# A change to a kernel

A Trainium2 kernel in raw Bass. Each change is traced through the code before it is run; then its result is given, and at the end why.

## The inputs

From the reference program:

~~~python
kernel_name = 'mk_gnn_resnorm_d1_gnn_r8_23a17b'
~~~

The reference program's inputs, by name, type and shape:

~~~text
x: float32 [12500, 160]
src: int32 [400000]
dst: int32 [400000]
edge_attr_4: float32 [400000, 4]
edge_attr_64: float32 [400000, 64]
node_vec1: float32 [12500, 1]
L0_gnn_lin1_ws: float32 [64, 64]
L0_gnn_lin1_wv: float32 [32, 32]
L0_gnn_fc_w1: float32 [64, 64]
L0_gnn_fc_w2: float32 [64, 224]
L0_gnn_sc_ws: float32 [64, 96]
L0_gnn_sc_wv: float32 [32, 32]
L0_gnn_lin2_ws: float32 [96, 96]
L0_gnn_lin2_wv: float32 [128, 32]
~~~

## The kernel

This version passes the check below. Parts that the changes do not touch are left out, as marked.

~~~python
from contextlib import ExitStack
import numpy as np
import concourse.bass as bass
from concourse import mybir
F32 = mybir.dt.float32
I32 = mybir.dt.int32
ALU = mybir.AluOpType
ACT = mybir.ActivationFunctionType
AX = mybir.AxisListType
ds = bass.ds
P = 128
N, E = 12500, 400000
S, V, HID = 64, 32, 64
F = S + 3 * V
SO = S + V
WN = 2 * S + 3 * V
PW = 14 * V
K4 = 4
AW = F
TW = AW - P
EPS = 1e-5
TILES = 3128
EP = TILES * P
QT = 4
QUADS = TILES // QT
W = 32
W8 = 8
CHECKS = 15
RING = 8
ROUNDS = QUADS // RING
REST = QUADS - ROUNDS * RING
GROUP = 2
PRING = 4
# ... lines 34 to 43 left out
NBLK = (N + P - 1) // P
REAL = -(-E // P)
LAST_REAL = REAL - (QUADS - 1) * QT
EARLY_QUAD = QUADS - 2
SPARE_FREE = QUADS - REST + 2
assert 0 < LAST_REAL <= QT and REST == 6 and ROUNDS == NBLK - 1
LASTN = N - (NBLK - 1) * P
CB = 4
SLOTS = 8
# ... lines 53 to 59 left out
HIGH = V * (PICK[2][0] + 5 * PICK[2][1] - 1)
assert LOW_STEP >= AW and HIGH >= V * (PICK[3][0] + 5 * PICK[3][1])
CHUNKS = K4 * F // P
CHUNKED = NBLK // CB * CB
XW = F + 1
HCHUNKS = NBLK // CB
# ... lines 66 to 75 left out
C_S = C_W * SO ** -0.5
# ... lines 77 to 108 left out
def setup_block(nc, io, m):
    with ExitStack() as ctx:
        def sb(name, shape, dt=F32):
            return ctx.enter_context(nc.sbuf_tensor(name, shape, dt))
        def sem(name):
            return ctx.enter_context(nc.semaphore(name))
# ... lines 115 to 117 left out
        assert at_left + 2 * QUADS <= (TILES - E4_FIRST) * K4
# ... lines 119 to 140 left out
        l2s = sb("l2s", [P, 3, SO])
# ... lines 142 to 145 left out
        stage_s = sb("stage_s", [S, S])
        stage_sc = sb("stage_sc", [S, SO])
        tbase = sb("tbase", [P, TILES], I32)
        qbase = sb("qbase", [P, QUADS], I32)
        qfirst = sb("qfirst", [P, QUADS], I32)
        delta = later[:, at_left:at_left + QUADS - 1]
        after = later[:, at_left + QUADS:at_left + 2 * QUADS - 2]
        ext = sb("ext", [P, 14])
        iotr = sb("iotr", [P, ROUNDS - 1], I32)
        fence = sb("fence", [P, ROUNDS - 1])
        bad = sb("bad", [P, CHECKS])
        badn = sb("badn", [1, 1])
        psl = [ctx.enter_context(nc.psum_tensor(f"psl{i}", [P, 512], F32)) for i in range(2)]
# ... lines 159 to 193 left out
        rest = N - HCHUNKS * CB * P
        done = CB * HCHUNKS
        block = ctx.enter_context(nc.Block())
        loads = [(stage_sc[:], io["sc_ws"])]
        for i in range(K4):
            r = slice(V * i, V * i + V)
            loads += [(l2s[r, :, :], io["lin2_ws"].rearrange("(q r) d -> r q d", r=V)),
                      (l2v[r, :, :], io["lin2_wv"].rearrange("(q r) d -> r q d", r=V))]
        for i in range(3):
            loads.append((scv[V * i:V * i + V, :], io["sc_wv"]))
        late = []
        for half in range(2):
            r = slice(S * half, S * half + S)
            at = 0
            for src, width in W_ORDER:
                late.append((m.fc2[r, 256 * half + at:256 * half + at + width], io["fc_w2"][:, src:src + width]))
                at += width
            late.append((m.fc1[r, r], io["fc_w1"]))
        n_w, n_fcw = 16 * len(loads), 16 * len(late)
        @block.sync
        def _(sp):
            sp.dma_start(stage_s[:], io["lin1_ws"]).then_inc(s_lin1, 16)
            for i in range(K4):
                sp.dma_start(l1v[V * i:V * i + V, :], io["lin1_wv"]).then_inc(s_lin1, 16)
            def load_x(c, width):
# ... lines 219 to 221 left out
                sp.dma_start(xa[:, c % SLOTS, 0:width], io["xaT"][:, c * CB * P:c * CB * P + width]).then_inc(s_xin[c % SLOTS], 16)
                sp.dma_start(xz[:, c % SLOTS, :], io["xzT"][:, c * P:c * P + P]).then_inc(s_xin[c % SLOTS], 16)
            def load_dst(half):
                tiles = slice(TILES // 2 * half, TILES // 2 * half + TILES // 2)
                sp.dma_start(m.dst[:, tiles], io["dstT"][:, tiles]).then_inc(s_dst[half], 16)
                sp.dma_start(tbase[:, tiles], io["tile_base"][:, tiles].to_broadcast([P, TILES // 2])).then_inc(s_dst[half], 16)
            load_x(0, CB * P)
            sp.dma_start(a_rows[:], io["aP"]).then_inc(s_a, 16)
            sp.dma_start(m.a[:], io["aT"]).then_inc(s_a, 16)
            for c in range(1, HCHUNKS):
# ... lines 232 to 236 left out
                if c == 9:
                    for j in range(QT):
                        sp.dma_start(qbase[W * j:W * j + W, :], io["quad_base"][j:j + 1, :].to_broadcast([W, QUADS])).then_inc(s_bases, 16)
                    sp.dma_start(qfirst[:], io["quad_base"][0:1, :].to_broadcast([P, QUADS])).then_inc(s_bases, 16)
            load_x(HCHUNKS, rest)
            sp.dma_start(m.e4[:, 0:E4_FIRST, :], io["e4T"][:, 0:E4_FIRST, :]).then_inc(s_edge, 16)
            sp.wait_ge(s_fc, 1)
            sp.sem_inc(s_tick, 1)
            for dst, src in late:
                sp.dma_start(dst, src).then_inc(s_fcw, 16)
# ... lines 247 to 250 left out
        def _(pool):
# ... lines 252 to 256 left out
            nc.gpsimd.iota(iotr[:], pattern=[[P, ROUNDS - 1]], base=P, channel_multiplier=0).then_inc(s_iota, 1)
            nc.gpsimd.iota(m.spare[:], pattern=[[1, 1]], base=SPARE, channel_multiplier=1).then_inc(s_iota, 1)
            for dst, src in loads:
                pool.dma_start(dst, src).then_inc(s_w, 16)
            pool.wait_ge(s_src, 16)
            for t in range(AHEAD * QT):
                nc.gpsimd.indirect_dma_start(
                    out=xg[:, t, :], out_offset=None, in_=io["xg"],
                    in_offset=bass.IndirectOffsetOnAxis(ap=m.src[:, t:t + 1], axis=0)).then_inc(s_xrow[t // QT], 16)
# ... lines 266 to 269 left out
        def _(dve):
            step = [0]
            def then(ins):
                ins.then_inc(s_dve, 1)
# ... lines 274 to 280 left out
            nc.vector.tensor_scalar(lw1[0:S, 0:S], stage_s[:], S ** -0.5, None, ALU.mult)
            for i in range(2, K4):
                r = slice(V * i, V * i + V)
                nc.vector.tensor_scalar(lw1[r, r], l1v[r, :], V ** -0.5, None, ALU.mult)
            for i in range(K4):
                r = slice(V * i, V * i + V)
                last = nc.vector.tensor_scalar(lw1z[r, r], l1v[r, :], V ** -0.5, None, ALU.mult)
            last.then_inc(s_lw, 1)
            def high_part(n, kind, c):
# ... lines 290 to 300 left out
                if blocks == CB:
                    nc.vector.tensor_scalar(out[:, CB - 1, 0:P], psr[n % 3][:, P:2 * P], scale[:, CB - 1, :], None, ALU.mult)
                nc.vector.tensor_tensor(out[:, :, P:F], psr[n % 3][:, 0:V * blocks].rearrange("p (b c) -> p b c", c=V),
                                        scale.to_broadcast([P, blocks, V]), ALU.mult).then_inc(s_highcp, 1)
            def identity():
                dve.wait_ge(s_iota, 7)
                then(nc.vector.tensor_copy(iotf[:], iot[:]))
                nc.vector.tensor_scalar(m.ident[:], iotf[:], 0.0, None, ALU.is_equal).then_inc(s_ident, 1)
                nc.vector.tensor_scalar(m.earlier[:], iotf[:], 0.0, None, ALU.is_lt)
                nc.vector.tensor_copy(m.win[:], iotw[:])
                nc.vector.tensor_copy(rowp[:], iotp[:]).then_inc(s_row, 1)
            def clear():
# ... lines 313 to 318 stand in the diff
                then(nc.vector.tensor_copy(place[:, 0:2], psp))
                nc.vector.tensor_scalar(dist[:], m.win[:], place[:, 0:1], None, ALU.subtract)
                then(nc.vector.tensor_copy(far[:], iotk[:]))
                then(nc.vector.tensor_scalar(far[:], far[:], place[:, 1:2], 1e6, ALU.not_equal, ALU.mult))
                then(nc.vector.tensor_tensor(m.shift[:], dist[:].unsqueeze(1).to_broadcast([P, K4, W]),
                                             far[:].unsqueeze(2).to_broadcast([P, K4, W]), ALU.add))
                nc.vector.tensor_scalar(m.ahalf[:], m.a[:], 0.5, None, ALU.mult)
            def axis(t, r, i):
# ... lines 327 to 333 stand in the diff
            def lin2_weights(k):
                for n, (part, to, scale) in enumerate(lin2_rows()):
                    if n // 5 != k:
                        continue
                    r, chunk = slice(V * (n % 4), V * (n % 4) + V), m.w5[:, n // 4, :]
                    if to is None:
                        nc.vector.tensor_scalar(chunk[r, 0:SO], l2s[r, part, :], scale, None, ALU.mult)
                    else:
                        nc.vector.tensor_scalar(axis(chunk[:, SO:2 * SO], r, to), l2v[r, part, :], scale, None, ALU.mult)
            def quarter(k):
                return slice(TILES // 4 * k, TILES // 4 * k + TILES // 4)
# ... lines 345 to 352 left out
            def earlier_starts():
                nc.vector.memset(m.off[:, 1, 0:1], -1e6)
                nc.vector.tensor_tensor(m.off[:, 1, 1:QUADS], qbase[:, 0:QUADS - 1], qfirst[:, 1:QUADS], ALU.subtract)
            def window_steps():
                nc.vector.tensor_tensor(delta, qfirst[:, 1:QUADS], qfirst[:, 0:QUADS - 1], ALU.subtract)
                nc.vector.tensor_tensor(fence[:], tbase[:, (2 * RING + 1) * QT:TILES:RING * QT], iotr[:], ALU.subtract)
            def quad_reach():
                then(nc.vector.tensor_tensor(after, qbase[:, 0:QUADS - 2], qfirst[:, 2:QUADS], ALU.subtract))
# ... lines 361 to 436 left out
        def _(pe):
            pe.wait_ge(s_ones, 1)
            def keep_warm(columns):
                nc.tensor.matmul(psf[:, 0:columns], ones[:], wide[:, 0:columns], start=True, stop=True)
            for n in range(6):
                keep_warm(512)
# ... lines 443 to 446 left out
            def last_axis(n, blocks, last):
                r = slice(0, V * blocks)
                return nc.tensor.matmul(psr[n % 3][:, r], last[r, :], lw1z[r, r], start=True, stop=True)
            def turn(j):
                pe.wait_ge(s_xrow[j], 16 * QT)
                for t in range(QT):
                    nc.tensor.matmul(pxt[:, P * t:P * t + P], xg[:, QT * j + t, 0:P], m.ident[:], start=True, stop=True,
                                     is_transpose=True, skip_group_check=True)
                pe.wait_ge(s_xlast, j + 1)
                nc.tensor.matmul(pxz[:, 0:P], xlast[:], m.ident[:], start=True, stop=True,
                                 is_transpose=True, skip_group_check=True).then_inc(s_xps, 1)
            for n, (kind, c) in enumerate(UNITS):
# ... lines 459 to 462 left out
                if kind == "h":
                    if n < WARM_UNITS:
                        keep_warm(256)
                    pe.wait_ge(s_xin[c % SLOTS], 32 * (c // SLOTS + 1))
                    left, last = xa[:, c % SLOTS, :], xz[:, c % SLOTS, :]
                else:
                    pe.wait_ge(s_xcp, c + 1)
                    pe.wait_ge(s_xzcp, c + 1)
                    left, last = xt[:], xzt[:]
# ... lines 472 to 474 left out
                for b in range(min(blocks, CB - 1)):
                    ins = rows_of(n, b, LASTN if blocks == 2 and b == 1 else P, left)
                ins.then_inc(s_low, 1)
# ... lines 478 to 481 left out
                last_axis(n, blocks, last).then_inc(s_high, 1)
                if n == 2:
                    pe.wait_ge(s_row, 1)
                    for k in range(2):
                        ins = nc.tensor.matmul(psp[:, k:k + 1], rowp[:, k, :], ones[0:1, 0:1], start=True, stop=True)
                    ins.then_inc(s_place, 1)
# ... lines 488 to 491 left out
        def _(act):
            act.dma_start(m.src[:, 0:SRC_FIRST], io["srcT"][:, 0:SRC_FIRST]).then_inc(s_src, 16)
            act.dma_start(m.es[:], io["esP"][:, 0:2 * CH]).then_inc(m.es_loaded, 16)
# ... lines 495 to 497 left out
            def low_half(n, kind, c):
# ... lines 499 to 502 left out
                for b in range(2 if (kind, c) == ("h", HCHUNKS) else CB - 1):
                    width = LASTN if (kind, c) == ("h", HCHUNKS) and b == 1 else P
                    r = slice(0, width)
# ... lines 506 to 510 left out
                    ins = nc.scalar.activation(out, psl[n % 2][r, P * b:P * b + P], ACT.Copy, scale=scale)
                ins.then_inc(s_lowcp, 1)
            def store(c):
# ... lines 514 to 520 left out
                else:
                    act.dma_start(m.h[done * P:done * P + P, :], hrow[:, c % SLOTS, 0, :]).then_inc(s_hout[c % SLOTS], 16)
                    act.dma_start(m.h[done * P + P:N, :], hrow[0:LASTN, c % SLOTS, 1, :]).then_inc(s_hout[c % SLOTS], 16)
            for n, (kind, c) in enumerate(UNITS):
                if x_unit(n + 1):
                    act.wait_ge(s_xps, UNITS[n + 1][1] + 1)
                    nc.scalar.activation(xt[:], pxt[:], ACT.Copy).then_inc(s_xcp, 1)
# ... lines 528 to 532 left out
def edge_block(nc, io, m):
    with ExitStack() as ctx:
        def sb(name, shape, dt=F32):
            return ctx.enter_context(nc.sbuf_tensor(name, shape, dt))
        def sem(name):
            return ctx.enter_context(nc.semaphore(name))
# ... lines 539 to 543 left out
        tsum = sb("tsum", [P, 2, 512])
        shifts = sb("shifts", [P, PRING, 2, K4, W])
        aggsb = sb("aggsb", [P, 2, AW])
        ag = sb("nag", [P, K4 * AW])
        xin = sb("nxin", [P, F + 2 * P])
        turned = sb("turned", [P, CHUNKS, P])
        act_s = sb("act_s", [P, S])
# ... lines 551 to 558 left out
        before = sb("before", [P, P])
# ... lines 560 to 564 left out
        psw = [ctx.enter_context(nc.psum_tensor(f"psw{b}", [P, QT, 256], F32)) for b in range(2)]
        psx = ctx.enter_context(nc.psum_tensor("psx", [P, 2 * CH], F32))
        pst = ctx.enter_context(nc.psum_tensor("pst_e", [P, 512], F32))
        psd = ctx.enter_context(nc.psum_tensor("psd", [P, 512], F32))
        psg = ctx.enter_context(nc.psum_tensor("psg", [P, 512], F32))
# ... lines 570 to 581 left out
        rows_loaded = [sem(f"rows_loaded{p}") for p in range(PLACES)]
        pad_cleared = sem("pad_cleared")
        hot_ready = sem("hot_ready")
        prod_ready = sem("prod_ready")
        shifts_ready = sem("shifts_ready")
        tiles_summed = sem("tiles_summed")
        tsum_copied = sem("tsum_copied")
        quad_summed = sem("quad_summed")
# ... lines 590 to 595 stand in the diff
        n_gate = sem("n_gate")
        n_mul = sem("n_mul")
        n_res = sem("n_res")
        n_stats = sem("n_stats")
        n_aggr = sem("n_aggr")
        n_var = sem("n_var")
        n_std = sem("n_std")
        n_rstd = sem("n_rstd")
# ... lines 604 to 623 left out
        def weigh(out, w, vec, blocks, frm, axes, n):
# ... lines 625 to 631 left out
            ev = vec[:, :, S + V * axes.start:S + V * axes.stop].rearrange("p t (i c) -> p t i c", c=V)
            return nc.vector.tensor_tensor(out, w_part, ev, ALU.mult)
        def all_products(out, w, vec, n):
            weigh(out, w, vec, (B5X, B5Y, B5Z), S, range(0, 3), n)
            weigh(out, w, vec, (B4X, B4Y), S + V, range(0, 2), n)
            weigh(out, w, vec, (B4Z,), S + V, range(2, 3), n)
            weigh(out, w, vec, (B3X, B3X + 1, B3X + 2), S + 2 * V, range(0, 3), n)
            w2 = out[:, :, V * B2A:V * B2A + 2 * S].rearrange("p t (b s c) -> p t b s c", s=2, c=V)[:, :, :, 0, :]
            halves = "p t (b c) -> p t b c"
            nc.vector.tensor_tensor(w2, w[:, :, 0:S].rearrange(halves, c=V), vec[:, :, 0:S].rearrange(halves, c=V), ALU.mult)
            return nc.vector.tensor_tensor(out[:, :, V * B1A:V * B1A + S], w[:, :, S + 3 * V:WN], vec[:, :, 0:S], ALU.mult)
        def work_bufs(o, y, yn, small, small2):
            o.y, o.yn = y, yn
            o.act_s, o.vec_s = small[:, 0:S], small[:, S:S + 3 * V]
# ... lines 646 to 648 left out
        def input_bufs(o, sums, inputs, turned_sums):
            o.ag, o.xin, o.turned = sums, inputs, turned_sums
            o.xr, o.xs, o.xv = inputs[:, 0:F], inputs[0:S, F:F + P], inputs[0:3 * V, F + P:F + 2 * P]
            return o
        def psum_bufs(o, four, last, lin):
            o.four, o.last, o.lin = four, last, lin
            return o
        main = psum_bufs(input_bufs(Shared(), ag[:], xin[:], turned[:]), psx[:], psx[:, 0:P], psx[:, 0:2 * SO])
        main.y, main.yn, main.act_s, main.vec_s = y, yn[:], act_s[:], vec_s[:]
        main.tanh_g, main.gate, main.stats, main.aggr, main.rstd = tanh_g[:], gate, stats[:], aggr[:], rstd[:]
        late = psum_bufs(input_bufs(Shared(), ag[:], xin[:], turned[:]), psx[:], psx[:, 0:P], psx[:, 0:2 * SO])
        work_bufs(late, gsum[:, 0:F], gsum[:, F:2 * F], gsum[:, 2 * F:3 * F], gsum[:, 3 * F:4 * F])
        def spare_bufs(v):
            def slots(x, z):
                return rows[:, 16 * v + x:16 * v + z, :].rearrange("p k f -> p (k f)")
            at, work = 16 * v + (8 if v else 4), 16 * v + (4 if v else 7)
            o = input_bufs(Shared(), slots(0, K4), slots(at - 16 * v, at - 16 * v + 3)[:, 0:F + 2 * P],
# ... lines 666 to 672 stand in the diff
            miss = sp.value_load(m.misses[0:1, 0:1], min_val=0, max_val=CHECKS * P)
# ... lines 674 to 688 stand in the diff
                sp.dma_start(io["out"][ds(k * P, width), :], bufs.yn[0:width, :]).then_inc(n_out, 16)
            def round_of(R, quads, loading, storing):
                if loading:
                    sp.wait_ge(agg_stored[0], 16 * ((RING // 2) * R + 1))
                    sp.sem_inc(loads_seen, 1)
                    node_load(R - 2, P, main, 0, storing)
# ... lines 695 to 702 stand in the diff
                if storing and quads == RING:
                    node_store(R - 3, P, main)
            def load_sources():
                sp.dma_start(m.src[:, SRC_FIRST:TILES], io["srcT"][:, SRC_FIRST:TILES]).then_inc(src_loaded, 16)
            with sp.If(miss == 0):
                load_sources()
                round_of(2, RING, True, False)
                with sp.Fori(3, ROUNDS) as R:
                    round_of(R, RING, True, True)
                round_of(ROUNDS, REST, True, True)
                for b in range(2):
                    sp.wait_ge(agg_stored[b], 16 * (QUADS // 2))
                sp.sem_inc(loads_seen, 1)
                node_sums(NBLK - 1, LASTN, spare[1], 2)
                node_store(ROUNDS - 3, P, main)
                node_store(ROUNDS - 2, P, late)
                node_store(NBLK - 2, P, spare[0])
                node_store(NBLK - 1, LASTN, spare[1])
                sp.wait_ge(n_out, 16 * NBLK)
            with sp.Else():
                load_sources()
                sp.wait_ge(g_zero, 1)
                with sp.Fori(0, AGG_ROWS // P) as b:
                    sp.dma_start(m.agg[ds(b * P, P), :], gsum[:]).then_inc(g_cleared, 16)
                sp.wait_ge(g_cleared, 16 * (AGG_ROWS // P))
                def tile(q, u, first):
# ... lines 729 to 731 left out
                    h = S * (u % 2)
                    sp.dma_start(es[0:S, 0:P], io["esP"][h:h + S, ds(q * CH + P * (u // 2), P)]).then_inc(g_es, 16)
                    sp.dma_start(dstrow[:], io["dst"][ds(QT * q + u, 1), :].to_broadcast([P, P])).then_inc(g_dst, 16)
                for u in range(QT):
                    tile(0, u, u == 0)
                with sp.Fori(1, QUADS) as q:
# ... lines 738 to 745 left out
                node_load(NBLK - 1, LASTN, main, 0, True)
                node_store(NBLK - 1, LASTN, main)
                sp.wait_ge(n_out, 16 * NBLK)
        @block.gpsimd
        def _(pool):
# ... lines 751 to 754 left out
            def gather(q, j, summed):
# ... lines 756 to 761 left out
                nc.gpsimd.indirect_dma_start(
                    out=rows[:, p * QT + j, :], out_offset=None, in_=m.h,
                    in_offset=bass.IndirectOffsetOnAxis(ap=m.src[:, t:t + 1], axis=0)).then_inc(rows_loaded[p], 16)
# ... lines 765 to 770 left out
            with pool.If(miss == 0):
                for q in range(AHEAD, QUADS):
                    for j in range(QT if q < QUADS - 1 else LAST_REAL):
# ... lines 774 to 787 left out
        def _(act):
            miss = act.value_load(m.misses[0:1, 0:1], min_val=0, max_val=CHECKS * P)
            def load(r):
                act.dma_start(es[:], io["esP"][:, ds(r * (2 * CH), 2 * CH)]).then_inc(es_loaded, 16)
            def load_edges(q):
# ... lines 793 to 796 left out
                tiles = slice(E4_FIRST + q * E4_PIECE, E4_FIRST + (q + 1) * E4_PIECE)
                act.dma_start(m.e4[:, tiles, :], io["e4T"][:, tiles, :]).then_inc(e4_loaded, 16)
# ... lines 799 to 805 left out
            def copy_out(q, i, b, free):
# ... lines 807 to 809 left out
                for k in range(K4):
                    r = slice(W * k, W * k + W)
                    ins = nc.scalar.activation(aggsb[r, b, :], joined(psg[r, :], k), ACT.Copy)
                ins.then_inc(agg_copied, 1)
            bases = [act.alloc_register(f"base{u}") for u in range(RING)]
            def load_bases(R, quads):
                act.load(bases[0:quads], m.base[0:1, ds(R * RING, quads)])
            def store(q, i, b, u, free):
                at = act.snap(bases[u], min_val=0, max_val=N - 1)
                act.wait_ge(agg_copied, q + 1)
# ... lines 820 to 825 left out
                act.dma_start(m.agg[ds(at, W), :].rearrange("n (k c) -> k n c", k=K4),
                              aggsb[:, b, :]).then_inc(agg_stored[b], 16)
            def copy_tiles(q, b):
                act.wait_ge(tiles_summed, q + 1)
                nc.scalar.activation(tsum[:, b, 0:PW], pst[:, 0:PW], ACT.Copy).then_inc(tsum_copied, 1)
            def node_copy(k, width, bufs):
                act.wait_ge(n_turned, 2 * k + 1)
                src = bufs.four.rearrange("p (c n) -> p c n", c=4)[:, :, 0:width]
                nc.scalar.activation(bufs.turned[:, 0:4, 0:width], src, ACT.Copy).then_inc(n_freed, 1)
# ... lines 835 to 840 stand in the diff
                act.sem_inc(n_tick, 1)
                nc.scalar.activation(bufs.act_s[r, :], bufs.lin[r, 0:S], ACT.Silu, scale=m.a[r, col])
                nc.scalar.activation(bufs.tanh_g[r, :], bufs.lin[r, S:SO], ACT.Tanh, scale=m.ahalf[r, col])
                nc.scalar.activation(bufs.vec_s[r, :], bufs.lin[r, SO:2 * SO], ACT.Copy, scale=m.a[r, col]).then_inc(n_freed, 1)
            def node_std(k, width, bufs):
                act.wait_ge(n_var, k + 1)
                nc.scalar.activation(bufs.rstd[0:width, :], bufs.rstd[0:width, :], ACT.Sqrt).then_inc(n_std, 1)
            def round_of(R, quads, first, turning, gating, edges=False):
                rest = quads < RING
                for u in range(quads):
                    i, b = R * (RING // 2) + u // 2, u % 2
                    if b == 0 and not (rest and u == quads - 2):
                        activate(i + 1, True, not (rest and u == quads - 4))
                    if gating and u == 1:
                        node_gates(R - 3, P, main)
                    if turning and u == (3 if rest else 5):
                        node_copy(R - 2, P, main)
                    if turning and u == (4 if rest else 7):
                        node_copy_last(R - 2, P, main)
                    if u or not first:
                        copy_out(R * RING + u - 1, i - 1 + b, 1 - b, not first or u >= 3)
# ... lines 862 to 869 stand in the diff
                        load_edges(u)
                    if gating and u == 6:
                        node_std(R - 3, P, main)
            with act.If(miss == 0):
                activate(0, False, True)
                round_of(0, RING, True, False, False)
                round_of(1, RING, False, False, False, True)
                round_of(2, RING, False, True, False)
                for R in range(3, ROUNDS):
                    round_of(R, RING, False, True, True)
# ... lines 880 to 890 stand in the diff
                node_std(NBLK - 2, P, spare[0])
                node_std(NBLK - 1, LASTN, spare[1])
            with act.Else():
                for q in range(E4_PIECES):
                    load_edges(q)
                with act.Fori(0, TILES) as t:
                    act.wait_ge(g_hid, t + 1)
                    nc.scalar.activation(hid[0:S, 0:P], psx[0:S, 0:P], ACT.Silu,
                                         scale=HID ** -0.5).then_inc(g_act, 1)
                    act.wait_ge(g_sum, t + 1)
                    for h, bank in enumerate((pst, psd)):
                        ins = nc.scalar.activation(gsum[:, 2 * AW * h:2 * AW * h + 2 * AW], bank[:, 0:2 * AW], ACT.Copy)
                    ins.then_inc(g_copy, 1)
                def node_all(k, width):
                    node_copy(k, width, main)
                    node_copy_last(k, width, main)
                    node_gates(k, width, main)
# ... lines 908 to 910 left out
                node_all(NBLK - 1, LASTN)
        @block.vector
        def _(dve):
            miss = dve.value_load(m.misses[0:1, 0:1], min_val=0, max_val=CHECKS * P)
            def window_hits(I, u):
                tiles = ds((I * RING + u) * QT, 2 * QT)
# ... lines 917 to 919 left out
            def products(I, u, tiles=QT):
# ... lines 921 to 928 left out
                nc.vector.tensor_tensor(
                    sel[:, q % PRING, :, :, :], hot[:, u // 2 % 2, QT * b:QT * b + QT, :].unsqueeze(2).to_broadcast([P, QT, K4, W8]),
                    m.e4[:, ds(q * QT, QT), :].unsqueeze(3).to_broadcast([P, QT, K4, W8]), ALU.mult)
# ... lines 932 to 942 left out
                nc.vector.tensor_tensor(
                    shifts[:, q % PRING, :, :, :].rearrange("p h k n -> p h (k n)"),
                    shift.unsqueeze(1).to_broadcast([P, 2, P]),
                    m.off[:, :, ds(q, 1)].to_broadcast([P, 2, P]),
                    ALU.is_equal).then_inc(shifts_ready, 1)
            def node_residual(k, width, bufs, following):
                r = slice(0, width)
                vec = bufs.y[r, S:F].rearrange("p (d i) -> p d i", i=3)
                dve.wait_ge(n_freed, 3 * k + 3)
                if following:
                    dve.wait_ge(n_norm, k)
                nc.vector.tensor_scalar(bufs.gate[r, :], bufs.tanh_g[r, :], 0.5, 0.5, ALU.mult, ALU.add).then_inc(n_gate, 1)
                nc.vector.tensor_tensor(bufs.y[r, 0:S], bufs.act_s[r, :], bufs.xr[r, 0:S], ALU.add)
                dve.wait_ge(n_gate, k + 1)
                nc.vector.tensor_tensor(vec, bufs.vec_s[r, :].rearrange("p (d i) -> p d i", i=3),
                                        bufs.gate[r, :].unsqueeze(2).to_broadcast([width, V, 3]), ALU.mult).then_inc(n_mul, 1)
                dve.wait_ge(n_mul, k + 1)
                nc.vector.tensor_tensor(bufs.y[r, S:F], bufs.y[r, S:F], bufs.xr[r, S:F], ALU.add).then_inc(n_res, 1)
# ... lines 961 to 971 left out
            def node_normalise(k, width, bufs, stored):
                r = slice(0, width)
# ... lines 974 to 979 left out
                nc.vector.tensor_scalar(bufs.yn[r, :], bufs.y[r, :], bufs.aggr[r, 0:1], bufs.rstd[r, :], ALU.subtract, ALU.mult).then_inc(n_norm, 1)
# ... lines 981 to 988 left out
            def round_of(R, quads, first, finishing, stored):
                for u in range(quads):
                    products(R, u, LAST_REAL if quads < RING and u == quads - 1 else QT)
                    if finishing and u == 2:
                        node_residual(R - 3, P, main, stored)
                    if finishing and u == 3:
                        node_stats(R - 3, P, main)
                    if finishing and u == 4:
                        node_moments(R - 3, P, main)
                    if finishing and u == 5:
                        node_variance(R - 3, P, main)
                    if finishing and u == 7:
                        node_normalise(R - 3, P, main, stored)
            with dve.If(miss == 0):
# ... lines 1003 to 1013 left out
                for I in range(E4_ROUNDS, ROUNDS):
                    round_of(I, RING, False, True, True)
                round_of(ROUNDS, REST, False, True, True)
                node_finish(ROUNDS - 2, P, late, False)
                node_finish(NBLK - 2, P, spare[0], False)
                node_finish(NBLK - 1, LASTN, spare[1], False)
                node_normalise(ROUNDS - 3, P, main, True)
                node_normalise(ROUNDS - 2, P, late, False)
                node_normalise(NBLK - 2, P, spare[0], False)
                node_normalise(NBLK - 1, LASTN, spare[1], False)
            with dve.Else():
# ... lines 1025 to 1028 left out
                with dve.Fori(0, TILES) as t:
                    step = [0]
                    def then(ins):
                        ins.then_inc(g_step, 1)
# ... lines 1033 to 1036 left out
                    nc.vector.tensor_tensor(same[:], dstrow[:], m.dst[:, ds(t, 1)].to_broadcast([P, P]), ALU.is_equal).then_inc(g_step, 1)
                    step[0] += 1
                    nc.vector.tensor_copy(idx[:, 0:1], m.src[:, ds(t, 1)]).then_inc(g_idx, 1)
                    dve.wait_ge(g_step, t * STEPS + step[0])
                    then(nc.vector.tensor_tensor(before[:], same[:], m.earlier[:], ALU.mult))
                    then(nc.vector.tensor_reduce(nbefore[:, 0:1], before[:], AX.X, ALU.max))
                    then(nc.vector.tensor_tensor(rowf[:, 0:1], m.spare[:], m.dst[:, ds(t, 1)], ALU.subtract))
                    then(nc.vector.tensor_tensor(rowf[:, 1:2], rowf[:, 0:1], nbefore[:, 0:1], ALU.mult))
                    then(nc.vector.tensor_tensor(row[:], rowf[:, 1:2], m.dst[:, ds(t, 1)], ALU.add))
                    for k in range(K4):
                        nc.vector.tensor_tensor(gsel[:, k, :], same[:], m.e4[:, ds(t, 1), k].to_broadcast([P, P]), ALU.mult)
# ... lines 1048 to 1054 left out
                node_all(NBLK - 1, LASTN, True)
        @block.tensor
        def _(pe):
# ... lines 1058 to 1061 left out
            def weights(r, b):
                if b == 0:
                    pe.wait_ge(hid_ready, r + 1)
                for c in range(2):
                    at = CH * b + P * c
                    ins = nc.tensor.matmul(psw[b][:, 2 * c:2 * c + 2, 0:WN], hid[:, at:at + P],
                                           m.fc2[:].rearrange("p (t w) -> p t w", t=2)[:, :, 0:WN], start=True, stop=True)
                ins.then_inc(w_ready, 1)
            def sum_tiles(q):
                pe.wait_ge(prod_ready, q + 1)
                for j in range(QT):
                    ins = nc.tensor.matmul(pst[W * j:W * j + W, 0:PW], sel[:, q % PRING, j, :, :], prod[:, q % PRING, j, :],
                                           start=True, stop=True, tile_position=(0, W * j))
                ins.then_inc(tiles_summed, 1)
            def combine(q, b, before):
                pe.wait_ge(tsum_copied, q + 1)
                pe.wait_ge(shifts_ready, q + 1)
                for h in range(1 + before):
                    sums = tsum[:, b ^ h, :]
                    low = sums[:, LOW_AT:LOW_AT + 2 * LOW_STEP].rearrange("p (s c) -> p s c", s=2)[:, :, 0:AW]
                    nc.tensor.matmul(psg[0:2 * W, 0:2 * AW].rearrange("p (s c) -> p s c", s=2), shifts[:, q % PRING, h, 0:2, :], low,
                                     start=(h == 0), stop=(h == before), tile_position=(0, 0))
                    ins = nc.tensor.matmul(psg[2 * W:P, 0:HIGH], shifts[:, q % PRING, h, 2:K4, :], sums[:, 0:HIGH],
                                           start=(h == 0), stop=(h == before), tile_position=(0, 2 * W))
                ins.then_inc(quad_summed, 1)
            def node_turn(k, width, bufs, c, landed):
                pe.wait_ge(n_in[c], landed)
                eye = m.ident[0:width, 0:width]
                for n in range(4):
                    ins = nc.tensor.matmul(bufs.four[:, P * n:P * n + width], bufs.ag[0:width, P * n:P * n + P], eye, start=True,
                                           stop=True, is_transpose=True, skip_group_check=True)
                ins.then_inc(n_turned, 1)
            def node_turn_last(k, width, bufs):
                pe.wait_ge(n_freed, 3 * k + 1)
                nc.tensor.matmul(bufs.last[:, 0:width], bufs.ag[0:width, 4 * P:5 * P], m.ident[0:width, 0:width], start=True,
                                 stop=True, is_transpose=True, skip_group_check=True).then_inc(n_turned, 1)
            def node_lin(k, width, bufs):
# ... lines 1099 to 1111 stand in the diff
                    q, i, b = R * RING + u, R * (RING // 2) + u // 2, u % 2
                    if not (rest and u == quads - 1):
                        weights(i + b, 1 - b)
                    if b == 0 and not (rest and u == quads - 2):
                        if gating and u in (0, 2):
                            pe.wait_ge(n_freed, 3 * R - (6 if u else 7))
                        if turning and u == 6:
                            pe.wait_ge(n_freed, 3 * R - 5)
                        hidden(i + 1)
                    if gating and u == 1:
                        node_lin(R - 3, P, main)
                    if turning and u == (3 if rest else 5):
                        if rest:
                            pe.wait_ge(n_freed, 3 * R - 6)
                        node_turn(R - 2, P, main, 0, 32 * (R - 1))
                    if turning and u == (4 if rest else 7):
                        node_turn_last(R - 2, P, main)
# ... lines 1129 to 1136 stand in the diff
                round_of(0, RING, True, False, False)
                round_of(1, RING, False, False, False)
                round_of(2, RING, False, True, False)
                for R in range(3, ROUNDS):
# ... lines 1141 to 1154 stand in the diff
                        t = q * QT + u
                        pe.wait_ge(g_es, 16 * (t + 1))
                        nc.tensor.matmul(psx[:, 0:P], m.fc1[0:S, :], es[0:S, 0:P], start=True, stop=True).then_inc(g_hid, 1)
                        pe.wait_ge(g_act, t + 1)
                        nc.tensor.matmul(psw[0][:, 0, 0:WN], hid[0:S, 0:P], m.fc2[0:S, 0:WN], start=True, stop=True).then_inc(g_w, 1)
                        pe.wait_ge(g_prod, t + 1)
                        for k in range(K4):
                            at = AW * (k % 2)
                            ins = nc.tensor.matmul((pst, psd)[k // 2][:, at:at + AW], gsel[:, k, :], picked(prod[:, 0, 0, :], k),
                                                   start=True, stop=True, skip_group_check=True)
                        ins.then_inc(g_sum, 1)
                def node_all(k, width, following):
                    if following:
                        pe.wait_ge(n_freed, 3 * k)
                    node_turn(k, width, main, 0, 32 * (k + 1))
                    node_turn_last(k, width, main)
                    node_lin(k, width, main)
# ... lines 1172 to 1174 left out
                node_all(NBLK - 1, LASTN, True)
def build(nc, io):
    with ExitStack() as ctx:
        def sb(name, shape, dt=F32):
            return ctx.enter_context(nc.sbuf_tensor(name, shape, dt))
# ... lines 1180 to 1182 left out
        m.src = sb("src_cols", [P, TILES], I32)
# ... lines 1184 to 1186 left out
        m.base = sb("window_base", [1, QUADS], I32)
        m.off = sb("tile_offset", [P, 2, QUADS])
        m.misses = sb("misses", [1, 1], I32)
        m.a = sb("a_cols", [P, NBLK])
        m.ahalf = sb("a_half", [P, NBLK])
        m.ident = sb("ident", [P, P])
        m.earlier = sb("earlier", [P, P])
        m.win = sb("win", [P, W])
        m.shift = sb("shift", [P, K4, W])
# ... lines 1196 to 1202 stand in the diff
        m.es_loaded = ctx.enter_context(nc.semaphore("es_loaded"))
        m.rows = sb("rows", [P, PLACES * QT, F])
        m.prod = sb("prod", [P, PRING, QT, PW])
        m.h_stored = [ctx.enter_context(nc.semaphore(f"h_stored{c}")) for c in range(SLOTS)]
        m.h_stores = [16 * (len(range(c, HCHUNKS, SLOTS)) + (2 if c == HCHUNKS % SLOTS else 0)) for c in range(SLOTS)]
        setup_block(nc, io, m)
        edge_block(nc, io, m)
def kernel(x, src, dst, edge_attr_4, edge_attr_64, node_vec1, L0_gnn_lin1_ws, L0_gnn_lin1_wv, L0_gnn_fc_w1,
# ... lines 1211 to 1213 left out
    x, src, dst = np.asarray(x), np.asarray(src), np.asarray(dst)
# ... lines 1215 to 1217 left out
    src, dst = padded(src, src[-1:]), padded(dst, dst[-1:])
    e4, es = padded(e4, np.zeros_like(e4[:1])), padded(es, np.zeros_like(es[:1]))
    xT = np.concatenate([x[:, :S].T, x[:, S:].reshape(N, V, 3).transpose(2, 1, 0).reshape(3 * V, N)])
# ... lines 1221 to 1229 left out
    xN = np.zeros((NBLK, P, F + 2 * P), xT.dtype)
    xN[:, :, 0:F] = np.concatenate([x, np.zeros((NBLK * P - N, F), x.dtype)]).reshape(NBLK, P, F)
    xN[:, 0:S, F:F + P], xN[:, 0:3 * V, F + P:] = xp[:, 0:S], xp[:, S:F]
    tile_base = dst.reshape(TILES, P)[:, 0]
    arrays = {
        "xg": np.concatenate([xT.T, np.asarray(node_vec1).reshape(N, 1)], axis=1),
        "quad_base": tile_base.reshape(QUADS, QT).T,
        "xN": xN.reshape(NBLK * P, F + 2 * P), "xaT": xq[0:P], "aT": a.reshape(NBLK, P).T, "aP": strided(a[:, :whole]).reshape(CHUNKED, P).T, "xzT": xz.reshape(V, chunks, CB, P).transpose(2, 0, 1, 3).reshape(CB * V, chunks * P),
        "srcT": src.reshape(TILES, P).T, "dstT": dst.reshape(TILES, P).T, "dst": dst.reshape(TILES, P),
        "tile_base": dst.reshape(TILES, P)[:, 0:1].T,
        "e4T": e4.reshape(TILES, P, K4).transpose(1, 0, 2),
        "esP": es.reshape(QUADS, 2, 2, P, S).transpose(2, 4, 0, 1, 3).reshape(2 * S, QUADS * CH),
# ... lines 1242 to 1246 left out
    io, launch = {}, {}
    for name, a in arrays.items():
        a = np.ascontiguousarray(a)
        launch[f"in_{name}"] = a
        io[name] = nc.dram_tensor(f"in_{name}", a.shape, mybir.dt.from_np(a.dtype), kind="ExternalInput").ap()
    io["out"] = nc.dram_tensor("out", (N, F), F32, kind="ExternalOutput").ap()
    build(nc, io)
    return run_bass_kernel_spmd(nc, [launch], core_ids=[0]).results[0]["out"]
~~~

## The check

Each version is built for the chip and then run in the instruction-level simulator with its race detector on. The run must end, and the outputs must be finite and agree with the reference within bounds. A version can fail by a data race, a semaphore race, a deadlock, NaN or inf, wrong values, a read of memory that it has not written, or a refusal by the build. The simulator fills memory that was never written with NaN and refuses most reads of bytes that still belong to an earlier tile. The race detector takes semaphore waits and drains, with what follows from them, as order. Queue order serves between TensorE's matmuls and transposes, except in the row-tile case below; on another engine it does not order a compute instruction's write after an earlier compute instruction's read, whatever the distance. It also counts as data races, when nothing orders them, two engines on one PSUM bank and 32-partition quadrant, reads included; two matmuls from different row tiles of one tiling mode into one bank and quadrant; and two Pool instructions in which different Q7 cores both read or both write the same 16 partitions, the cores being counted from each operand's start partition. A wait on an engine's compute instruction covers its earlier compute instructions. Most reads of SBUF or PSUM bytes last written under another tensor's name are refused, padding included.

## Change 1, to the kernel above

~~~diff
--- before.py
+++ after.py
@@ -313,6 +313,7 @@
                 nc.vector.memset(m.fc2[:], 0.0)
                 nc.vector.memset(m.fc1[:], 0.0).then_inc(s_fc, 1)
                 nc.vector.memset(m.w5[:], 0.0)
+                nc.vector.memset(m.mscs[:], 0.0)
                 then(nc.vector.memset(m.mscv[:], 0.0))
             def shift_pattern():
                 dve.wait_ge(s_place, 1)
@@ -327,7 +328,7 @@
                 return t[r, :].rearrange("p (d i) -> p d i", i=3)[:, :, i]
             def self_weights():
                 dve.wait_ge(s_w, n_w)
-                nc.vector.tensor_scalar(m.mscs[:], stage_sc[:], S ** -0.5, None, ALU.mult)
+                nc.vector.tensor_scalar(m.mscs[:, 0:SO], stage_sc[:], S ** -0.5, None, ALU.mult)
                 for i in range(3):
                     r = slice(V * i, V * i + V)
                     nc.vector.tensor_scalar(axis(m.mscv, r, i), scv[r, :], V ** -0.5, None, ALU.mult)
@@ -590,6 +591,7 @@
         agg_copied = sem("agg_copied")
         agg_stored = [sem(f"agg_stored{b}") for b in range(2)]
         n_in = [sem(f"n_in{c}") for c in range(3)]
+        n_x = [sem(f"n_x{v}") for v in range(2)]
         n_turned = sem("n_turned")
         n_freed = sem("n_freed")
         n_lin = sem("n_lin")
@@ -666,7 +668,8 @@
                            slots(11, 15).rearrange("p (c n) -> p c n", n=P))
             work_bufs(o, rows[:, work, :], rows[:, work + 1, :], rows[:, work + 2, :], rows[:, work + 3, :])
             bank = psw[v][:].rearrange("p t w -> p (t w)")
-            return psum_bufs(o, bank[:, 0:512], bank[:, 512:512 + P], bank[:, 512 + P:512 + P + 2 * SO])
+            o.all = bank[:, 0:512 + P]
+            return psum_bufs(o, bank[:, 0:512], bank[:, 512:512 + P], (pst, psg)[v][:, 0:2 * SO])
         spare = [spare_bufs(v) for v in range(2)]
         @block.sync
         def _(sp):
@@ -674,15 +677,14 @@
             def node_sums(k, width, bufs, c):
                 nodes, r = ds(k * P, width), slice(0, width)
                 sp.dma_start(bufs.ag[r, :], m.agg[nodes, :]).then_inc(n_in[c], 16)
-            def node_inputs(k, width, bufs, c):
-                nodes, r = ds(k * P, width), slice(0, width)
-                sp.dma_start(bufs.xin, io["xN"][ds(k * P, P), :]).then_inc(n_in[c], 16)
+            def node_inputs(k, width, bufs, arrived):
+                sp.dma_start(bufs.xin, io["xN"][ds(k * P, P), :]).then_inc(arrived, 16)
             def node_load(k, width, bufs, c, free):
                 if free:
                     sp.wait_ge(n_res, k)
                 sp.sem_inc(loads_seen, 1)
                 node_sums(k, width, bufs, c)
-                node_inputs(k, width, bufs, c)
+                node_inputs(k, width, bufs, n_in[c])
             def node_store(k, width, bufs):
                 sp.wait_ge(n_norm, k + 1)
                 sp.sem_inc(loads_seen, 1)
@@ -695,8 +697,8 @@
                 if quads < RING:
                     sp.wait_ge(prod_ready, SPARE_FREE)
                     sp.sem_inc(loads_seen, 1)
-                    node_inputs(NBLK - 2, P, spare[0], 1)
-                    node_inputs(NBLK - 1, LASTN, spare[1], 2)
+                    node_inputs(NBLK - 2, P, spare[0], n_x[0])
+                    node_inputs(NBLK - 1, LASTN, spare[1], n_x[1])
                     sp.wait_ge(agg_stored[1], 16 * (EARLY_QUAD // 2))
                     sp.sem_inc(loads_seen, 1)
                     node_sums(NBLK - 2, P, spare[0], 1)
@@ -835,6 +837,11 @@
             def node_copy_last(k, width, bufs):
                 act.wait_ge(n_turned, 2 * k + 2)
                 nc.scalar.activation(bufs.turned[:, 4, 0:width], bufs.last[:, 0:width], ACT.Copy).then_inc(n_freed, 1)
+            def spare_copy(v, k, width):
+                bufs = spare[v]
+                act.wait_ge(n_turned, 2 * k + 2)
+                src = bufs.all.rearrange("p (c n) -> p c n", c=CHUNKS)[:, :, 0:width]
+                nc.scalar.activation(bufs.turned[:, :, 0:width], src, ACT.Copy).then_inc(n_freed, 2)
             def node_gates(k, width, bufs):
                 r, col = slice(0, width), ds(k, 1)
                 act.wait_ge(n_lin, k + 1)
@@ -862,8 +869,6 @@
                     copy_tiles(R * RING + u, b)
                     if u or not first:
                         store(R * RING + u - 1, i - 1 + b, 1 - b, (u - 1) % RING, not first or u >= 3)
-                    if rest and u == 5:
-                        node_gates(R - 2, P, late)
                     if u == 0:
                         load_bases(R, quads)
                     if edges:
@@ -880,11 +885,10 @@
                 round_of(ROUNDS, REST, False, True, True)
                 copy_out(QUADS - 1, QUADS // 2 - 1, 1, True)
                 store(QUADS - 1, QUADS // 2 - 1, 1, REST - 1, True)
-                node_copy(NBLK - 2, P, spare[0])
-                node_copy_last(NBLK - 2, P, spare[0])
+                node_gates(ROUNDS - 2, P, late)
+                spare_copy(0, NBLK - 2, P)
                 node_gates(NBLK - 2, P, spare[0])
-                node_copy(NBLK - 1, LASTN, spare[1])
-                node_copy_last(NBLK - 1, LASTN, spare[1])
+                spare_copy(1, NBLK - 1, LASTN)
                 node_gates(NBLK - 1, LASTN, spare[1])
                 node_std(ROUNDS - 3, P, main)
                 node_std(ROUNDS - 2, P, late)
@@ -1099,13 +1103,32 @@
                 pe.wait_ge(n_freed, 3 * k + 2)
                 both, outs, outv = (bufs.lin[0:width, x:y] for x, y in ((0, 2 * SO), (0, SO), (SO, 2 * SO)))
                 steps = [(both, bufs.turned[:, n, 0:width], m.w5[:, n, :]) for n in range(CHUNKS)]
-                steps += [(outs, bufs.xs[:, 0:width], m.mscs[:]), (outv, bufs.xv[:, 0:width], m.mscv[:])]
+                steps += [(outs, bufs.xs[:, 0:width], m.mscs[:, 0:SO]), (outv, bufs.xv[:, 0:width], m.mscv[:])]
                 for n, (out, left, right) in enumerate(steps):
                     ins = nc.tensor.matmul(out, left, right, start=(n == 0), stop=(n == len(steps) - 1), skip_group_check=True)
                 ins.then_inc(n_lin, 1)
-            def keep_warm(times):
-                for n in range(times):
-                    nc.tensor.matmul(pst[:, 0:256], m.ident[:], tsum[:, 0, 0:256], start=True, stop=True)
+            def spare_inputs(v, width):
+                bufs = spare[v]
+                pe.wait_ge(n_x[v], 16)
+                nc.tensor.matmul(bufs.lin[0:width, :], bufs.xs[:, 0:width], m.mscs[:], start=True, stop=False, skip_group_check=True)
+                nc.tensor.matmul(bufs.lin[0:width, SO:2 * SO], bufs.xv[:, 0:width], m.mscv[:], start=False, stop=False,
+                                 skip_group_check=True)
+            def spare_turn(v, k, width):
+                bufs = spare[v]
+                pe.wait_ge(n_in[1 + v], 16)
+                eye = m.ident[0:width, 0:width]
+                for n in range(CHUNKS):
+                    out = bufs.four[:, P * n:P * n + width] if n < 4 else bufs.last[:, 0:width]
+                    ins = nc.tensor.matmul(out, bufs.ag[0:width, P * n:P * n + P], eye, start=True, stop=True, is_transpose=True,
+                                           skip_group_check=True)
+                ins.then_inc(n_turned, 2)
+            def spare_sums(v, k, width):
+                bufs = spare[v]
+                pe.wait_ge(n_freed, 3 * k + 2)
+                for n in range(CHUNKS):
+                    ins = nc.tensor.matmul(bufs.lin[0:width, :], bufs.turned[:, n, 0:width], m.w5[:, n, :], start=False,
+                                           stop=(n == CHUNKS - 1), skip_group_check=True)
+                ins.then_inc(n_lin, 1)
             def round_of(R, quads, first, turning, gating):
                 rest = quads < RING
                 for u in range(quads):
@@ -1129,8 +1152,6 @@
                     if u or not first:
                         combine(q - 1, 1 - b, not first or u >= 2)
                     sum_tiles(q)
-                    if rest and u == 5:
-                        node_lin(R - 2, P, late)
             with pe.If(miss == 0):
                 hidden(0)
                 weights(0, 0)
@@ -1141,14 +1162,14 @@
                     round_of(R, RING, False, True, True)
                 round_of(ROUNDS, REST, False, True, True)
                 combine(QUADS - 1, 1, True)
-                keep_warm(6)
-                node_turn(NBLK - 2, P, spare[0], 1, 32)
-                node_turn_last(NBLK - 2, P, spare[0])
-                node_lin(NBLK - 2, P, spare[0])
-                keep_warm(2)
-                node_turn(NBLK - 1, LASTN, spare[1], 2, 32)
-                node_turn_last(NBLK - 1, LASTN, spare[1])
-                node_lin(NBLK - 1, LASTN, spare[1])
+                node_lin(ROUNDS - 2, P, late)
+                spare_turn(0, NBLK - 2, P)
+                spare_inputs(0, P)
+                pe.wait_ge(agg_copied, QUADS)
+                spare_inputs(1, LASTN)
+                spare_sums(0, NBLK - 2, P)
+                spare_turn(1, NBLK - 1, LASTN)
+                spare_sums(1, NBLK - 1, LASTN)
             with pe.Else():
                 with pe.Fori(0, QUADS) as q:
                     for u in range(QT):
@@ -1196,7 +1217,7 @@
         m.spare = sb("spare", [P, 1], I32)
         m.fc1 = sb("fc1", [P, P])
         m.fc2 = sb("fc2", [P, 2 * 256])
-        m.mscs = sb("mscs", [S, SO])
+        m.mscs = sb("mscs", [S, 2 * SO])
         m.mscv = sb("mscv", [3 * V, 3 * V])
         m.w5 = sb("w5", [P, CHUNKS, 2 * SO])
         m.es = sb("es", [P, 2 * CH])
~~~

### Trace

1. Hunks in order.
- `clear` gains `memset(m.mscs[:], 0.0)` on the vector engine.
- `self_weights` now writes `m.mscs[:, 0:SO]`.
- New semaphores `n_x[0..1]`.
- `spare_bufs` adds `o.all` (floats 0:640 of `psw[v]`) and moves `lin` to `(pst, psg)[v][:, 0:192]`.
- `node_inputs` takes a semaphore; the spares signal `n_x` instead of `n_in[1]`, `n_in[2]`.
- ACT gains `spare_copy`, which adds 2 to `n_freed`; the late `node_gates` moves from round u=5 to after the last store.
- PE splits the spare work into `spare_inputs`, `spare_turn` and `spare_sums`, drops `keep_warm`, and moves the late `node_lin` behind `combine(QUADS - 1, ...)`.
- `m.mscs` grows from 96 to 192 columns, 384 bytes a partition.

2. Constants. N=12500 gives NBLK=98 and LASTN=84. TILES=3128 gives QUADS=782, ROUNDS=97, REST=6. The late block is k=95 and the spares are k=96 and k=97. F=160, SO=96, CHUNKS=5. SPARE_FREE is 778.

3. `m.mscs` contents: is the right half written before PE reads it? The memset covers all 192 columns. `self_weights` overwrites 0:96, so 96:192 stays zero. Could the two vector writes be unordered? The memset stands directly before `then(nc.vector.memset(m.mscv[:], 0.0))`, the pattern that already serves `m.w5`. The body of `then` past its increment is left out. `self_weights` writes `m.mscv` under the same relation, and a wait on the `mscv` memset covers the earlier one. Main `node_lin` reads only `m.mscs[:, 0:SO]`, which keeps its shape equal to `outs`.

4. View shapes. `psw[v]` is [128,4,256], 1024 floats, two banks. `four` is bank 0 and `last` is floats 512:640 in bank 1. `all` is 640 floats, split by c=5 into 128 each. Spare `turned` is slots 11..14, 4*160=640 floats, n=128, so 5 chunks. `turned[:, :, 0:width]` and `src` are both [128,5,width], for 128 and for 84. One ACT read spans two banks; the Trainium skill's advanced-details page says trn2 lets one instruction read several PSUM banks.

5. Does `spare_turn` overwrite `psw` while the vector engine still reads it? `sum_tiles(781)` makes PE wait for `prod_ready` 782. PE then runs `combine` and only later the transposes. Every product has finished by then, assuming the increment sits on the last product as its name indicates; its line is in an omitted part. The old code turned into the same banks at the same point, but the argument here rests on PE's own wait of 782.

6. `pst` for spare 0. The last PE write is `sum_tiles(781)` and the last ACT read is `copy_tiles(781)`, which raises `tsum_copied` to 782. `combine(781)` waits `tsum_copied` at q+1=782. `spare_inputs(0)` follows it in the PE stream, so no ACT read of that bank is open.

7. `psg` for spare 1. `combine(781)` writes it, and ACT `copy_out(781)` reads four partition slices and raises `agg_copied` to 782. PE executes `pe.wait_ge(agg_copied, QUADS)` directly before `spare_inputs(1, LASTN)`. The increment is on the last of the four copies and covers the earlier ones. That closes the conflict.

8. Written bits, spare 0. The first matmul has start=True over 128 rows and columns 0:192. It writes xs times mscs, with zeros in 96:192, and sets the bits. The second, start=False on 96:192, adds. Then come PE writes to `psg` and five start=False sums into `pst`. Does anything with start=True enter `pst` in between? `spare_turn(0)` ran before and goes to `psw[0]`; `spare_inputs(1)` starts in `psg`; the old `keep_warm`, which wrote `pst`, is gone. Spare 1 has M=84: its start clears quadrants 0..2 of `psg`, and only `spare_sums(0)` in `pst` and `spare_turn(1)` in `psw[1]` stand between. Both sums hold all seven terms. Operands start at partition 0 throughout (K of 64, 96, 128), so no second row tile arises.

9. `xin` arrival. SP issues the DMA with `n_x[v]`, one transfer, reaching 16; `spare_inputs` waits 16. `n_in[1]` and `n_in[2]` now each receive only `node_sums`, and `spare_turn` waits 16. Can the vector read of `xr` slip ahead of the input DMA? `node_residual` waits `n_freed` 3k+3, from `node_gates`, which waits `n_lin` k+1, which PE raises after its `n_x` wait. It is ordered for both spares.

10. Counters. At k=95, `node_copy` and `node_copy_last` leave `n_freed` at 287. `node_lin(95)` waits 3*95+2=287 and raises `n_lin` to 96. The late gates wait 96 and bring `n_freed` to 288. `spare_turn(0)` takes `n_turned` from 192 to 194; `spare_copy` waits 2*96+2=194. It adds 2 for 290, and `spare_sums(0)` waits 290. Gates make 291. For k=97: `n_turned` 196, `n_freed` 293, `n_lin` 98, then 294. ACT alone raises `n_freed` and PE alone raises `n_turned`, so no foreign increment meets a wait.

11. An increment of 2 on compute instructions: is it legal? The Trainium skill lists compute semaphores as incrementing by 1, while a DMA's must be 16. No printed compute instruction uses 2. The skill's overview line could be read as a rule or as the usual case, and no printed line of the builder settles it. This stays a residual risk of refusal, since a completion update that adds a constant already exists for DMAs.

12. Moved late work. Old `node_lin(95)` wrote `psx` in u=5. Now it follows everything. `hidden` calls in round 97 occur at u=0 and u=2 only, before `node_turn(95)` at u=3. Nothing overwrites `psx` or main `turned` after u=4. Main `xin` is last loaded for k=95 (`node_load(R - 2)`), so `xr` survives until residual(95). The late work buffers are `gsum`, used elsewhere only in the Else branch.

13. Deadlock walk. ACT: copy_out(781) needs combine(781), then store(781), then late gates need `node_lin(95)`, which PE issues right after combine. PE `spare_turn(0)` needs `n_in[1]`, behind `agg_stored[1]` of 16*390 only. The PE wait on `agg_copied` needs copy_out(781), which ACT issues before the late gates. `spare_sums(0)` needs `spare_copy(0)`, after late gates. `spare_turn(1)` needs `n_in[2]`, after both `agg_stored` at 16*391, satisfied by store(781), already issued. SP stores come after both sums loads. The vector engine runs `node_finish(95)` on 288, then 291, then 294. ACT reaches `node_std` only after all gates, while the vector engine normalises after all finishes. No circle is left.

14. Bank overlap in the tail. While ACT copies from `psw[0]`, PE is in `pst` or `psg`. While ACT gates spare 0 from `pst`, PE is in `psw[1]` and `psg`. Late gates read `psx`, untouched by PE. Spare row slots do not overlap: v=0 uses 0-3, 4-6, 7-10, 11-14 and v=1 uses 0-3, 8-10, 4-7, 11-14.

15. Weighing. No certain fault appears. The riskiest new access is the start=True matmul into `psg` for spare 1, closed by `pe.wait_ge(agg_copied, QUADS)`; the next is the `pst` one, closed by `pe.wait_ge(tsum_copied, q + 1)` in the last combine. The increment of 2 is the main open doubt. The forecast is a pass.

Verdict before the run: it passes the check (chance of passing: 87 in 100).

### Result

The version passed the check. It also gave the right result on a Trainium2 chip.

## Why change 1 passed

A near version failed with a data race:

~~~text
PsumBankConflict: PSUM bank conflict (core 0): Activation READ(psw0) and the earlier PE WRITE(psw0) both use PSUM bank 1, partitions 0-31, and nothing orders them: the earlier instruction is PE instruction #9586 and engine Activation is only synchronized with PE instructions through #9584.
Prior Instruction I-54470 :  PE Matmult out=[dt.float32@psw0_set+736:[[1024, 128], [1, 96]]] in=[dt.float32@mscv_set:[[96, 96], [1, 96]], dt.float32@rows_set+928:[[10240, 96], [1, 128]]] start_tensor_calc=False stop_tensor_calc=False tile_size=(128, 128) tile_position=(0, 0) 
[cut]
~~~

From that version to this one:

~~~diff
--- before.py
+++ after.py
@@ -670,5 +670,5 @@
             bank = psw[v][:].rearrange("p t w -> p (t w)")
             o.all = bank[:, 0:512 + P]
-            return psum_bufs(o, bank[:, 0:512], bank[:, 512:512 + P], bank[:, 512 + P:512 + P + 2 * SO])
+            return psum_bufs(o, bank[:, 0:512], bank[:, 512:512 + P], (pst, psg)[v][:, 0:2 * SO])
         spare = [spare_bufs(v) for v in range(2)]
         @block.sync
@@ -1166,7 +1166,8 @@
                 spare_turn(0, NBLK - 2, P)
                 spare_inputs(0, P)
+                pe.wait_ge(agg_copied, QUADS)
+                spare_inputs(1, LASTN)
                 spare_sums(0, NBLK - 2, P)
                 spare_turn(1, NBLK - 1, LASTN)
-                spare_inputs(1, LASTN)
                 spare_sums(1, NBLK - 1, LASTN)
             with pe.Else():
~~~

The easiest place to break is the overlap the change creates. After `spare_turn(0, NBLK - 2, P)` raises `n_turned`, ACT's `spare_copy` reads `o.all = bank[:, 0:512 + P]`, that is both banks of `psw[0]`, while PE goes straight on to `spare_inputs`. No wait holds PE back until that copy ends. The code is safe because `lin` is now `(pst, psg)[v][:, 0:2 * SO]`.

In the near version `lin` began at float 640 of `psw[v]`. The message's write at `psw0_set+736` is 640+96, the `mscv` matmul of `spare_inputs`. A bank holds 512 fp32, so it shares bank 1 with the copy's last chunk, 512:640. ACT was ordered only through PE #9584, likely the last transpose, and the write is #9586, two matmuls later. Disjoint columns do not help: the check's stated rule, and the PSUM page, go by bank and 32-partition quadrant.

The new homes are free. For `pst`, the last `combine` waits `tsum_copied` 782. For `psg`, `pe.wait_ge(agg_copied, QUADS)` follows `copy_out(781)`. Accumulation also holds: each `lin` bank sees one `start=True` at its first spare matmul, and no other matmul enters it before its sums end.

The trace in hindsight. Step 14 decided it: "While ACT copies from `psw[0]`, PE is in `pst` or `psg`" is the separation the near version lacked. Steps 6 and 7 show the two new banks are free, and step 8 closes the written bits. The counts in steps 10 and 13 recompute: 287, 288, 290, 291, 293, 294 for `n_freed`, and 16*390 and 16*391.

The result settles the doubt of step 11: an increment of 2 is accepted by the build and ran correctly on the chip. One phrase there is false as worded: "No printed compute instruction uses 2"; the diff prints two, on `n_freed` and `n_turned`. Two more phrases are loose, without harm. Step 14 puts PE in "`psw[1]` and `psg`" while ACT gates spare 0, but `spare_sums(1)` waits for `n_freed` 293, which lies past those gates' 291, so only `psw[1]` is written then. Step 13 puts `n_in[1]` behind `agg_stored[1]` "only", but the SP stream also waits for `prod_ready` 778 before it.

Step 3 rested on the left-out body of `then`, step 5 on the omitted `prod_ready` line, and steps 9 and 13 on the unprinted `node_finish`.

To carry over. When a PSUM copy is widened and matmuls are moved ahead of its completion, check for each that it writes another bank or quadrant than the copy reads, and that the last reader of its new bank is waited for.
